# A change to a kernel

A Trainium2 kernel in raw Bass. Each change is traced through the code before it is run; then its result is given, and at the end why.

## The inputs

From the reference program:

~~~python
kernel_name = 'mk_seq_postln_d1_jaxref_r8_fb465f'
_drawn_inputs = setup_inputs
def setup_inputs(seed: int=0):
    np.random.seed(seed)
    _w = jnp.asarray
    def _L0_attn_setup():
        import jax, jax.numpy as jnp
        import numpy as np
        HEADS = 16
        DIM_HEAD = 64
        HEIGHT = 16
        KERNEL = 5
        DILATION = 1
        ALPHA = 32 ** 2
        def stable_softmax(t, axis=-1, alpha=ALPHA):
            t = t / alpha
            t = t - jax.lax.stop_gradient(jnp.max(t, axis=axis, keepdims=True))
            return jax.nn.softmax(t * alpha, axis=axis)
        key = jax.random.key(seed)
        ks = jax.random.split(key, 5)
        b, n, dim = (4, 4097, 128)
        inner = HEADS * DIM_HEAD
        x = jax.random.normal(ks[0], (b, n, dim), dtype=jnp.float32)
        w_qkv = jax.random.normal(ks[1], (dim, 3 * inner), dtype=jnp.float32) * dim ** (-0.5)
        w_out = jax.random.normal(ks[2], (inner, dim), dtype=jnp.float32) * inner ** (-0.5)
        b_out = jax.random.normal(ks[3], (dim,), dtype=jnp.float32) * 0.02
        w_th = jax.random.normal(ks[4], (HEADS, HEADS), dtype=jnp.float32) * HEADS ** (-0.5)
        return {'x': x, 'w_qkv': w_qkv, 'w_out': w_out, 'b_out': b_out, 'w_th': w_th}
    _L0_attn_in = _L0_attn_setup()
    def _L0_ffn_setup():
        import jax, jax.numpy as jnp
        import numpy as np
        EPS = 1e-08
        def _ternary_linear(x, w):
            alpha = jnp.mean(jnp.abs(w))
            w_t = jnp.sign(w) * (jnp.abs(w) > 0.5 * alpha).astype(w.dtype)
            w_q = w + jax.lax.stop_gradient(w_t - w)
            d = x.shape[-1]
            rms = jnp.sqrt(jnp.sum(x * x, axis=-1, keepdims=True)) / jnp.sqrt(jnp.asarray(d, x.dtype))
            x_norm = x / (rms + EPS)
            return jnp.einsum('bsd,fd->bsf', x_norm, w_q)
        key = jax.random.key(seed)
        k1, k2, k3 = jax.random.split(key, 3)
        d_model, d_ff = (128, 512)
        B, S = (4, 512)
        x = jax.random.normal(k1, (B, S, d_model), dtype=jnp.float32)
        w_up = jax.random.normal(k2, (d_ff, d_model), dtype=jnp.float32) * 0.02
        w_down = jax.random.normal(k3, (d_model, d_ff), dtype=jnp.float32) * 0.02
        return {'x': x, 'w_up': w_up, 'w_down': w_down}
    _L0_ffn_in = _L0_ffn_setup()
    _d = {'L0_attn_x': _L0_attn_in['x'], 'L0_attn_w_qkv': _L0_attn_in['w_qkv'], 'L0_attn_w_out': _L0_attn_in['w_out'], 'L0_attn_b_out': _L0_attn_in['b_out'], 'L0_attn_w_th': _L0_attn_in['w_th'], 'L0_ffn_w_up': _L0_ffn_in['w_up'], 'L0_ffn_w_down': _L0_ffn_in['w_down']}
    _x0 = _d['L0_attn_x']
    _d['L0_attn_x'] = jax.random.normal(jax.random.fold_in(jax.random.key(seed), 1), (2, 1024, 128), dtype=_x0.dtype)
    del _x0
    return _d
def setup_inputs(seed=0):
    import zlib
    import numpy as np
    out = dict(_drawn_inputs(seed))
    spreads = {}
    factors = {'L0_attn_b_out': 2.782}
    for name, (base, spread) in spreads.items():
        noise = np.random.default_rng([zlib.crc32(name.encode()), seed]).standard_normal(out[name].shape)
        drawn = base * np.exp(spread * noise) if base else spread * noise
        out[name] = jnp.asarray(drawn.astype(out[name].dtype))
    for name, factor in factors.items():
        out[name] = (out[name] * factor).astype(out[name].dtype)
    return out
~~~

## The kernel

This version passes the check below. Parts that the changes do not touch are left out, as marked.

~~~python
import concourse.bass as bass
from concourse import mybir
from contextlib import ExitStack
F32 = mybir.dt.float32
F32R = mybir.dt.float32r
BF16 = mybir.dt.bfloat16
ALU = mybir.AluOpType
ACT = mybir.ActivationFunctionType
AX = mybir.AxisListType
RADD = bass.bass_isa.ReduceOp.add
B, N, D = 2, 1024, 128
H, DH = 16, 64
INNER = H * DH
FF = 512
P = 128
BLK = 16
SEG = BLK + 1
WIN = 3 * SEG - 1
PITCH = 64
IL = 8
ITER_TOK = 512
ITERS = B * N // ITER_TOK
IBLK = ITER_TOK // BLK
CHUNK = 256
CBLK = CHUNK // BLK
CPAIR = CBLK // 2
STEP_BLK = 4
SLOTS = IBLK // STEP_BLK
TILES = 2 * STEP_BLK
NEG = -float(2.0 ** 100)
LEAD = 2 * BLK
SCALE = float(DH) ** -0.5
EPS_LN, EPS_RMS = 1e-5, 1e-8
TPI = ITER_TOK // P
CT = CHUNK // P
CHUNKS = B * N // CHUNK
# ... lines 37 to 42 stand in the diff
    ctx = ExitStack()
    with ctx:
        def sb(name, shape, dt=F32):
            return ctx.enter_context(nc.sbuf_tensor(name, shape, dt))
        def sem(name):
            return ctx.enter_context(nc.semaphore(name))
        ident = sb("ident", [P, P])
        sel = sb("sel", [P, P], BF16)
        mask = sb("mask", [P, TILES * WIN], BF16)
        sel8 = sb("sel8", [P, IL])
        wth8 = sb("wth8", [P, H])
        kron = sb("kron", [P, P])
        zrow = sb("zrow", [LEAD, P])
        ones = sb("ones", [P, P])
        x0T = sb("x0T", [P, B])
        tsum = sb("tsum", [P, 8])
        v0T = sb("v0T", [P, 8 * B])
        exps = sb("exps", [P, 2, CT])
        eps_ln = sb("eps_ln", [P, 2, CT])
        b_sb = sb("b_sb", [P, 1])
        Gh = sb("Gh", [P, H, P], F32R)
        Gl = sb("Gl", [P, H, P], F32R)
        Mh = sb("Mh", [P, H, P], F32R)
        Ml = sb("Ml", [P, H, P], F32R)
        bosT = sb("bosT", [P, B])
        wuT = sb("wuT", [P, FF], F32R)
        wdT = sb("wdT", [P, FT, P], F32R)
        xTh = sb("xTh", [P, 3 * ITER_TOK], F32R)
        xTl = sb("xTl", [P, 3 * ITER_TOK], F32R)
        xT17 = sb("xT17", [P, ITERS, IBLK + 2, SEG])
        xw = [sb(f"xw{i}", [P, CPAIR, 2, P], F32R) for i in range(2)]
        raw = sb("raw", [P, CPAIR, P])
        xr = [sb("xr", [P, CT, P]), raw[:, 0:CT, :]]
        attnS = sb("attnS", [P, CHUNK])
        res = sb("res", [P, CT, P])
        x1n = [sb(f"x1n{i}", [P, CT, P]) for i in range(2)]
        x1Th = sb("x1Th", [P, CHUNK], F32R)
        x1Tl = sb("x1Tl", [P, CHUNK], F32R)
        gT, gTh, gTl = [sb("gT", [P, FT, CHUNK])], [sb("gTh", [P, FT, CHUNK], F32R)], [sb("gTl", [P, FT, CHUNK], F32R)]
        dS = sb("dS", [P, CHUNK])
        y2 = [sb(f"y2_{i}", [P, CT, P]) for i in range(2)]
# ... lines 84 to 134 left out
        bank = [ctx.enter_context(nc.psum_tensor(f"bank{i}", [P, 512], F32)) for i in range(8)]
        S_BANK, F_BANK, Y_BANK, T_BANK, C_BANK, O_BANK = 0, [1, 3], [2, 3], 4, [5, 6], 7
# ... lines 137 to 152 left out
        s_C, s_CTh, s_CTl = map(sem, ("s_C", "s_CTh", "s_CTl"))
# ... lines 154 to 159 left out
        f_dn, f_dS, f_back, f_hss, f_hroot, f_hden, f_weight, f_floor, f_y2, f_st2, f_agg2, f_var2, f_rstd2, f_out = map(sem, (
            "f_dn", "f_dS", "f_back", "f_hss", "f_hroot", "f_hden", "f_weight", "f_floor", "f_y2", "f_st2", "f_agg2", "f_var2",
            "f_rstd2", "f_out"))
        f_ss, f_shift2, f_out7 = map(sem, ("f_square_sum", "f_shift2", "f_out_last"))
# ... lines 164 to 192 left out
        def need(eng, semaphore, count):
            if count > 0:
                eng.wait_ge(semaphore, count)
        def pieces(I, par):
            n = 0
            for q in range(2):
                for a in range(3):
                    s0 = 1 + (I % 2) * ITER_TOK + par * CHUNK + BLK * (q + a - 2)
                    n += 2 if s0 < 1 or s0 + CHUNK > N else 1
            n += (I % 2 and par) + 2 * (I % 2 == 0 and par == 0)
            return n
        def landed(c):
            return 16 * sum(pieces(*divmod(d, 2)) for d in range(c + 1))
        def row_parts(n):
            return 4 if n % 4 == 3 else 1
        def rows_done(n):
            return 16 * sum(row_parts(m) for m in range(n + 1))
        def own(n):
            return n - 4 if n >= CHUNKS - 2 else n % 2
        def stored(n):
            return 16 * sum(row_parts(m) for m in range(n + 1) if own(m) == own(n))
        def o_parts(s):
            if s < 28:
                return [divmod(s - O_LAG, 4)] if s >= O_LAG else []
            return {28: [(5, 1), (5, 2)], 29: [(5, 3)], 30: [(6, 0)], 31: []}[s]
        FIRST = [11 + 4 * n for n in range(5)] + [30]
        def ffn(s):
            return [(n, s - first) for n, first in enumerate(FIRST) if -1 <= s - first < (9, 9, 9, 9, 5, 1)[n]]
        UP_BANK = {5: (0, 2), 6: (0, 2), 7: (6, 5)}
        AT_BANK = {7: 5}
        XT_BANK = {5: 4, 7: 5}
        DN_BANK = {5: 4, 6: 3, 7: 0}
        def up_bank(n, t):
            return bank[UP_BANK.get(n, F_BANK)[t]]
        def at_bank(n):
            return bank[AT_BANK.get(n, F_BANK[1])]
        def xt_bank(n):
            return bank[XT_BANK.get(n, F_BANK[1])]
        def dn_bank(n):
            return bank[DN_BANK.get(n, F_BANK[0])]
# ... lines 233 to 239 stand in the diff
            return gT[0] if n < 4 else gT[2] if n % 2 else gsq
        def gset(n):
            return {5: 2, 6: 1}.get(n, 0)
        def heads(i):
            return [8 * (i // 2) + i % 2 + 2 * k for k in range(4)]
        def pair(b):
            return heads(b // 2)[2 * (b % 2):2 * (b % 2) + 2]
        def Y_first(b):
            a, c = pair(b)
            return Yb[0][:, :, :].rearrange("p t (h i) -> p h t i", i=IL)[:, a:c + 1:2]
        def Y_out(b, chunk_par, h0):
            return Yb[chunk_par][:, :, IL * h0:IL * h0 + 2 * IL].rearrange("p t (h i) -> p h t i", i=IL)
        def ct_view(buf, sc, q):
            v = buf[:, :, :].rearrange("p h (r q s) -> p h r q s", q=2, s=BLK)
            return v[:, :, 2 * sc:2 * sc + 2, q, :].rearrange("p h r s -> p r h s")
        def c_view(s, q):
            return c_bank(s, q)[:, :].rearrange("p (r h s) -> p r h s", r=2, s=BLK)
        def f32(ap):
            return ap.bitcast(F32)
        block = ctx.enter_context(nc.Block())
        @block.sync
        def _(sp):
            def wk_load(half):
                cols = slice(512 * half, 512 * half + 512)
                sp.dma_start(w_sb[1][:, cols], w_qkv[:, INNER:2 * INNER][:, cols]).then_inc(s_wqk[2 + half], 16)
            def x_load(b):
                t0 = b * (NT // B)
                if b == 0:
                    wk_load(0)
                sp.dma_start(xq[:, t0:t0 + TPI, :], x[b, 1:1 + ITER_TOK, :].rearrange("(m p) c -> p m c", p=P)).then_inc(s_xq[2 * b], 16)
                if b == 0:
                    wk_load(1)
                    sp.dma_start(w_sb[2][:, :], w_qkv[:, 2 * INNER:3 * INNER]).then_inc(s_wv, 16)
                sp.dma_start(xq[:, t0 + TPI:t0 + 7, :], x[b, 1 + ITER_TOK:897, :].rearrange("(m p) c -> p m c", p=P)).then_inc(s_xq[2 * b + 1], 16)
                sp.dma_start(xq[0:112, t0 + 7, :], x[b, 897:1009, :]).then_inc(s_xq[2 * b + 1], 16)
                sp.dma_start(xq[112:127, t0 + 7, :], x[b, 1009:1024, :]).then_inc(s_xq[2 * b + 1], 16)
            x_load(0)
            sp.dma_start(wo_sb[:, :, :], w_out.rearrange("(t p) n -> p t n", p=P)).then_inc(s_wout, 16)
            def window(I, par):
                b = I // 2
# ... lines 280 to 318 left out
            def residual_rows(n):
                if n < CHUNKS - 1:
                    need(sp, f_res, n)
# ... lines 322 to 362 left out
        def _(pool):
# ... lines 364 to 391 left out
            def rows_high(c):
                pool.wait_ge(s_raw, landed(c))
                need(pool, s_C, 8 * (c - 1))
# ... lines 395 to 408 left out
            def variance_roots(n):
                pool.wait_ge(f_vin, n + 1)
                need(pool, f_ratio, n - 1)
                tt(roots[n % 2][:, :, :], var_in[n % 2][:, :, :], exps[:, 1, :].unsqueeze(1).broadcast_to([P, 2, CT]),
                   ALU.pow).then_inc(f_roots, 1)
            def hidden_low(n, t):
                pool.wait_ge(f_gh, 2 * n + t + 1)
                need(pool, f_dn, n)
# ... lines 417 to 421 left out
            def last_root(n):
                pool.wait_ge(f_var2, n + 1)
                need(pool, f_out, CT * (n - 1))
                tt(rstd2[n % 2][:, :], var2[:, :], exps[:, 0, :], ALU.pow).then_inc(f_rstd2, 1)
            for s in range(STEPS):
                for n, k in ffn(s):
# ... lines 428 to 433 left out
                for n, k in ffn(s):
# ... lines 435 to 453 left out
        def _(act):
# ... lines 455 to 495 left out
            def ct_hi(s):
                if s % 4 == 0:
                    need(act, s_O, s // 4 - 1)
                for q in range(2):
                    act.wait_ge(s_C, 2 * s + 1 + q)
                    copy(ct_view(CTh[s // 4 % 2], s % 4, q), c_view(s, q)).then_inc(s_CTh, 1)
            def at_hi(s):
                act.wait_ge(s_T, s + 1)
                copy(AT[:, 0, :], bank[T_BANK][:, :]).then_inc(s_ATh, 1)
            def y_out(s, b):
                if s < STEPS - 4:
                    if s % 4 == 0 and b == 0:
                        need(act, s_S, s)
                    part = 8 + 2 * s + b
                    act.wait_ge(s_Y, part + 1)
                    copy(Y_out(b, part // 8 % 2, 2 * (part % 8)),
                         bank[y_bank(s, b)][:, :].rearrange("p (h t i) -> p h t i", h=2, i=IL)).then_inc(s_Ye, 1)
            def stage(n):
                need(act, f_aT, n)
# ... lines 515 to 520 left out
                    act.wait_ge(s_O, n + 1)
                    add_bias(attnS[:, 0:CHUNK - 1], bank[O_BANK][:, 0:CHUNK - 1]).then_inc(f_stage, 1)
            def x1_hi(n):
                act.wait_ge(f_xT, n + 1)
                need(act, f_up, 2 * n)
                copy(x1Th[:, :], xt_bank(n)[:, 0:CHUNK]).then_inc(f_xTh, 1)
            def gelu(n, t):
                act.wait_ge(f_up, 2 * n + t + 1)
                if n < 5:
                    need(act, f_ss, n)
                elif n == 7:
                    act.wait_ge(f_gl, 10)
                nc.scalar.activation(gT[gset(n)][:, 2 * t:2 * t + 2, :], up_bank(n, t)[:, :].rearrange("p (f c) -> p f c", f=2),
                                     ACT.Gelu).then_inc(f_gelu, 1)
            def hidden_high(n, t):
                act.wait_ge(f_gelu, 2 * n + t + 1)
                need(act, f_dn, {5: 0, 6: 0, 7: 5}.get(n, n))
                o = slice(2 * t, 2 * t + 2)
                copy(gTh[gset(n)][:, o, :], gT[gset(n)][:, o, :]).then_inc(f_gh, 1)
            def squares(n, t):
                act.wait_ge(f_gelu, 2 * n + t + 1)
                o = slice(2 * t, 2 * t + 2)
                if n < 4:
                    act.wait_ge(f_gl, 2 * n + t + 1)
                elif n == 5:
                    act.wait_ge(f_gl, 12)
                elif n > 5:
                    act.wait_ge(f_ss, n - 1)
                nc.scalar.activation(squared(n)[:, o, :], gT[gset(n)][:, o, :], ACT.Square).then_inc(f_sum, 1)
            def down_out(n):
                act.wait_ge(f_dn, n + 1)
                need(act, f_back, n)
                copy(dS[:, :], dn_bank(n)[:, 0:CHUNK]).then_inc(f_dS, 1)
            def result(n):
                act.wait_ge(f_shift2, n + 1)
                for i in range(CT):
                    nc.scalar.activation(y2[own(n)][:, i, :], y2[own(n)][:, i, :], ACT.Identity, scale=rstd2[n % 2][:, i:i + 1],
                                         bias=shift2[n % 2][:, i:i + 1]).then_inc(f_out, 1)
            for s in range(STEPS):
                if s == LAG + 1:
# ... lines 561 to 580 stand in the diff
                for n, k in ffn(s):
                    if k == -1:
                        stage(n)
# ... lines 584 to 608 stand in the diff
            hidden_high(4, 1)
            squares(4, 0)
            squares(4, 1)
            gelu(5, 0)
            gelu(5, 1)
            hidden_high(5, 0)
            hidden_high(5, 1)
            result(3)
            x1_hi(6)
            squares(5, 0)
            stage(7)
            gelu(6, 0)
            gelu(6, 1)
            hidden_high(6, 0)
            hidden_high(6, 1)
            down_out(4)
            squares(5, 1)
            down_out(5)
            squares(6, 0)
            squares(6, 1)
            x1_hi(7)
            down_out(6)
            gelu(7, 0)
            hidden_high(7, 0)
            gelu(7, 1)
            hidden_high(7, 1)
            squares(7, 0)
            squares(7, 1)
            down_out(7)
            result(4)
            result(5)
            result(6)
            act.wait_ge(f_out7, 2)
            flat = out.rearrange("b n c -> (b n) c")
            t0 = B * N - P + 1
            act.dma_start(flat[t0:t0 + 112, :], y2[own(7)][0:112, 1, :]).then_inc(f_store[own(7)], 16)
            act.dma_start(flat[t0 + 112:B * N, :], y2[own(7)][112:P - 1, 1, :]).then_inc(f_store[own(7)], 16)
            act.dma_start(flat[B * N - N:B * N - N + 1, :], y2[own(7)][P - 1:P, 1, :]).then_inc(f_store[own(7)], 16)
        @block.vector
        def _(dve):
# ... lines 649 to 717 left out
            def ct_lo(s):
                for q in range(2):
                    dve.wait_ge(s_CTh, 2 * s + 1 + q)
                    v.tensor_tensor(ct_view(CTl[s // 4 % 2], s % 4, q), c_view(s, q),
                                    ct_view(f32(CTh[s // 4 % 2][:, :, :]), s % 4, q), ALU.subtract).then_inc(s_CTl, 1)
            def at_lo(s):
                dve.wait_ge(s_ATh, s + 1)
                v.tensor_tensor(AT[:, 1, :], bank[T_BANK][:, :], f32(AT[:, 0, :]),
                                ALU.subtract).then_inc(s_ATl, 1)
            def shift(s):
                k = s % 2
                scores = bank[S_BANK][:, 0:TILES * WIN].rearrange("p (t w) -> p t w", w=WIN)
                dve.wait_ge(s_S, s + 1)
                v.tensor_reduce(mx[k][:, :], scores, AX.X, ALU.max).then_inc(s_max, 1)
                dve.wait_ge(s_max, s + 1)
                v.tensor_tensor(E[k][:, :, 0:WIN], scores, mx[k][:, :].unsqueeze(2).broadcast_to([P, TILES, WIN]),
                                ALU.subtract).then_inc(s_sub, 1)
# ... lines 735 to 740 left out
            def residual(n):
                dve.wait_ge(f_aT, n + 1)
                dve.wait_ge(s_xr[n == 7], rows_done(n) if n < 7 else 16 * row_parts(n))
                need(dve, f_x1n, CT * n)
# ... lines 745 to 753 left out
                need(dve, f_roots, n - 1)
# ... lines 755 to 762 left out
            def up_input(n):
                dve.wait_ge(f_scales, n + 1)
                if n < CHUNKS - 2:
                    need(dve, f_y2, CT * (n - 1))
# ... lines 767 to 773 left out
            def hidden_high(n, t):
                dve.wait_ge(f_gelu, 2 * n + t + 1)
                need(dve, f_dn, n)
                o = slice(2 * t, 2 * t + 2)
                v.tensor_copy(gTh[gset(n)][:, o, :], gT[gset(n)][:, o, :]).then_inc(f_gh, 1)
            def hidden_low(n, t):
                dve.wait_ge(f_gh, 2 * n + t + 1)
                need(dve, f_dn, {5: 0, 6: 0, 7: 5}.get(n, n))
                o = slice(2 * t, 2 * t + 2)
                v.tensor_tensor(gTl[gset(n)][:, o, :], gT[gset(n)][:, o, :], f32(gTh[gset(n)][:, o, :]), ALU.subtract).then_inc(f_gl, 1)
            def hidden_sum(n):
                dve.wait_ge(f_ss, n + 1)
                need(dve, f_hroot, n)
                v.tensor_scalar(hss[:, :], ss_bank(n)[:, CHUNK:CHUNK + CT], 1.0 / FF, None, ALU.mult).then_inc(f_hss, 1)
            def second_sum(n):
                dve.wait_ge(f_hroot, n + 1)
                dve.wait_ge(f_back, n + 1)
                dve.wait_ge(f_ratio, n + 1)
                v.scalar_tensor_tensor(out=weight[:, :], in0=hroot[:, :], scalar=EPS_RMS, in1=ratio[:, n % 4, :],
                                       op0=ALU.add, op1=ALU.mult).then_inc(f_weight, 1)
                v.tensor_scalar(hden[:, :], hroot[:, :], EPS_RMS, None, ALU.add).then_inc(f_hden, 1)
                dve.wait_ge(f_weight, n + 1)
                need(dve, f_store[own(n)], stored(n) - 16 * row_parts(n))
                for i in range(CT):
                    v.scalar_tensor_tensor(out=y2[own(n)][:, i:i + 1, :], in0=x1n[own(n)][:, i:i + 1, :],
                                           scalar=weight[:, i:i + 1], in1=dn_bank(n)[:, P * i:P * i + P].unsqueeze(1),
                                           op0=ALU.mult, op1=ALU.add).then_inc(f_y2, 1)
                dve.wait_ge(f_hden, n + 1)
                v.scalar_tensor_tensor(out=floor[:, :], in0=hden[:, :], scalar=EPS_LN, in1=hden[:, :],
                                       op0=ALU.mult, op1=ALU.mult).then_inc(f_floor, 1)
            def second_norm(n):
                for i in range(CT):
                    dve.wait_ge(f_y2, CT * n + 1 + i)
                    v.bn_stats(st2[:, i, :], y2[own(n)][:, i, :]).then_inc(f_st2, 1)
                dve.wait_ge(f_st2, CT * (n + 1))
                for i in range(CT):
                    v.bn_aggr(mv2[n % 2][:, i, :], st2[:, i, :]).then_inc(f_agg2, 1)
                dve.wait_ge(f_agg2, CT * (n + 1))
                need(dve, f_rstd2, n)
                dve.wait_ge(f_floor, n + 1)
                v.tensor_tensor(var2[:, :], mv2[n % 2][:, :, 1], floor[:, :], ALU.add).then_inc(f_var2, 1)
            def result_shift(n):
                dve.wait_ge(f_rstd2, n + 1)
                need(dve, f_out, CT * (n - 1))
                v.scalar_tensor_tensor(out=shift2[n % 2][:, :], in0=mv2[n % 2][:, :, 0], scalar=-1.0, in1=rstd2[n % 2][:, :],
                                       op0=ALU.mult, op1=ALU.mult).then_inc(f_shift2, 1)
            def result(n):
                dve.wait_ge(f_rstd2, n + 1)
                for i in range(CT):
                    v.tensor_scalar(y2[own(n)][:, i, :], y2[own(n)][:, i, :], mv2[n % 2][:, i, 0:1], rstd2[n % 2][:, i:i + 1],
                                    ALU.subtract, ALU.mult).then_inc(f_out7, 1)
            dve.wait_ge(s_eps, 1)
            for s in range(STEPS):
                for n, k in ffn(s):
                    if k == 2:
# ... lines 829 to 849 stand in the diff
                        second_norm(n)
                    if k == 0 and n == 5:
                        residual(n)
                if s == STEPS - 1:
                    input_scale(5)
                    up_input(5)
                if s < 2:
                    absolute_sum(s)
                if s == 2:
                    below(0)
                if s == 3:
                    ternary(0)
                if 4 <= s < O_LAG:
                    fills(IN_STEP[s - 1][-1:])
                total(s)
                for n, k in ffn(s):
                    if k == 5 and n < 3:
                        second_sum(n)
                    if k == 7:
                        result_shift(n)
                if s < 2:
                    fills(IN_STEP[s])
                if s == 2:
                    below(1)
                    mix_weights()
                if s == 3:
                    ternary(1)
                if s == 4:
                    fills(IN_STEP[4][:1])
                if s == 6:
                    fills(IN_STEP[6][-1:])
                for n, k in ffn(s):
                    if k == 0 and n < 5:
# ... lines 883 to 892 stand in the diff
            hidden_low(4, 0)
            hidden_low(4, 1)
            input_scale(6)
            up_input(6)
            hidden_low(5, 0)
            hidden_low(5, 1)
            x1_lo(6)
            residual(7)
            hidden_low(6, 0)
            hidden_low(6, 1)
            input_scale(7)
            hidden_sum(4)
            up_input(7)
            second_sum(4)
            x1_lo(7)
            hidden_sum(5)
            second_norm(4)
            second_sum(5)
            hidden_sum(6)
            hidden_low(7, 0)
            second_norm(5)
            hidden_low(7, 1)
            result_shift(4)
            second_sum(6)
            hidden_sum(7)
            second_norm(6)
            result_shift(5)
            second_sum(7)
            second_norm(7)
            result_shift(6)
            result(7)
        @block.tensor
        def _(pe):
            mm = nc.tensor.matmul
            def split3(o, wh, wl, rh, rl, start=True, stop=True, **k):
                mm(o, wh, rh, start=start, stop=False, **k)
                mm(o, wh, rl, start=False, stop=False, **k)
                return mm(o, wl, rh, start=False, stop=stop, **k)
            def y_part(bk, chunk_cols, hs):
                for n, h in enumerate(hs):
# ... lines 933 to 986 left out
                        pe.wait_ge(s_ones, 1)
                        ins = mm(bnk[:, 0:2], ones[:, :], tsum[:, 0:2], start=True, stop=True)
                    elif kind == "v0":
                        pe.wait_ge(s_x0T, 16 * B)
                        for k in range(8):
                            for lo in range(0, P, 32):
                                c = P * k + lo
                                ins = mm(bnk[lo:lo + 32, 2 * k:2 * k + 2], w_sb[2][:, c:c + 32], x0T[:, :],
                                         start=True, stop=True)
                    elif kind == "bos":
                        pe.wait_ge(s_evd, read_no("D", "v0", 0))
                        for k in range(8):
                            for lo in range(0, P, 32):
                                ins = mm(bnk[lo:lo + 32, 0:2], wo_sb[:, k, lo:lo + 32], v0T[:, 2 * k:2 * k + 2],
                                         start=(k == 0), stop=(k == 7), skip_group_check=True)
                    ins.then_inc(s_fill, 1)
            pe.wait_ge(s_ident, 1)
            for i in range(16):
                nc.tensor.transpose(bank[7][:, 0:P], ident[:, :], ident[:, :])
            fills(FILLS)
            for b in range(8):
                if b % 2 == 0:
                    pe.wait_ge(s_eva, read_no("A", "g", b // 2))
                    pe.wait_ge(s_evd, read_no("D", "g", b // 2))
                if b >= 2:
                    pe.wait_ge(s_Ye, b - 1)
                y_part(Y_BANK[b % 2], slice(0, CHUNK), pair(b))
                if b % 2 == 1:
                    fills(BETWEEN[b // 2])
            pe.wait_ge(s_evd, read_no("D", "x", 1))
            pe.wait_ge(s_keys, 1)
            pe.wait_ge(s_zero, 2)
            pe.wait_ge(s_mask, MASKS)
            pe.wait_ge(s_sel, 1)
            def transposes(s):
                pe.wait_ge(s_norm, s + 1)
                need(pe, s_ATl, s)
                for r in range(2):
                    for f in range(2):
                        o = bank[T_BANK][:, 256 * r:256 * r + 256].rearrange("p (h s) -> p h s", s=BLK)
                        k = 4 * r + 2 * f
# ... lines 1028 to 1034 stand in the diff
                j, I = s % SLOTS, s // SLOTS
                for tile in range(TILES):
                    r, f, q = tile // 4, tile // 2 % 2, tile % 2
                    blk = STEP_BLK * j + 2 * r + q
                    ytile = 2 * (blk % CBLK) + f
                    keys = xT17[:, I, :, :].rearrange("p u s -> p (u s)")[:, SEG * blk:SEG * blk + WIN]
# ... lines 1041 to 1046 stand in the diff
                    late = slice(2 * SEG - 1, WIN)
                    ins = mm(bank[S_BANK][:, 0:TILES * WIN].rearrange("p (t w) -> p t w", w=WIN)[:, :, late], sel[:, :],
                             mask[:, :].rearrange("p (t w) -> p t w", w=WIN)[:, :, late],
                             start=False, stop=True, skip_group_check=True)
# ... lines 1051 to 1058 stand in the diff
                    pe.wait_ge(s_xwl, s // 4 + 1)
                for r in range(2):
                    m, col = 2 * (s % 4) + r, slice(256 * r, 256 * r + 256)
                    for n, (a, c) in enumerate(((0, 0), (1, 0), (0, 1))):
                        ins = []
                        for q in range(2):
                            row = slice(64 * q, 64 * q + WIN)
                            ins.append(mm(c_bank(s, q)[:, col], xw[s // 4 % 2][row, m, c, :], AT[row, a, col],
                                          start=(n == 0), stop=(n == 2)))
                for i in ins:
                    i.then_inc(s_C, 1)
            def o_part(n, p):
                if p == 0:
                    pe.wait_ge(s_CTl, 8 * (n + 1))
                    need(pe, f_stage, n)
                for h in range(4 * p, 4 * p + 4):
                    ins = split3(bank[O_BANK][:, 0:CHUNK], Mh[:, h, :], Ml[:, h, :], CTh[n % 2][:, h, :], CTl[n % 2][:, h, :],
                                 start=(h == 0), stop=(h == H - 1))
                if p == 3:
                    ins.then_inc(s_O, 1)
            def attn_back(n):
                pe.wait_ge(f_stage, n + 1)
                if n < 5:
                    need(pe, f_gelu, 2 * n)
                elif n == 6:
                    pe.wait_ge(f_gelu, 10)
                for i in range(CT):
                    ins = nc.tensor.transpose(at_bank(n)[:, P * i:P * i + P], attnS[:, P * i:P * i + P], ident[:, :])
                ins.then_inc(f_aT, 1)
            def x1_T(n):
                pe.wait_ge(f_x1n, CT * (n + 1))
                for i in range(CT):
                    ins = nc.tensor.transpose(xt_bank(n)[:, P * i:P * i + P], x1n[own(n)][:, i, :], ident[:, :])
                ins.then_inc(f_xT, 1)
            def up(n, t):
                if n < 5 and t == 0:
                    need(pe, f_y2, CT * n)
                if n == 4 and t == 1:
                    pe.wait_ge(f_res, 6)
                if n == 6:
                    pe.wait_ge(f_gelu, 11 + t)
                pe.wait_ge(f_xTl, n + 1)
                for f in range(2):
                    o = up_bank(n, t)[:, CHUNK * f:CHUNK * f + CHUNK]
                    w = wuT[:, P * (2 * t + f):P * (2 * t + f) + P]
                    mm(o, w, x1Th[:, :], start=True, stop=False)
                    ins = mm(o, w, x1Tl[:, :], start=False, stop=True)
                ins.then_inc(f_up, 1)
            def down(n):
                o = dn_bank(n)[:, 0:CHUNK]
                for k in range(FT):
                    pe.wait_ge(f_gl, 2 * n + k // 2 + 1)
                    mm(o, wdT[:, k, :], gTh[gset(n)][:, k, :], start=(k == 0), stop=False)
                    ins = mm(o, wdT[:, k, :], gTl[gset(n)][:, k, :], start=False, stop=(k == FT - 1))
                ins.then_inc(f_dn, 1)
            def down_back(n):
                pe.wait_ge(f_dS, n + 1)
                for i in range(CT):
                    ins = nc.tensor.transpose(dn_bank(n)[:, P * i:P * i + P], dS[:, P * i:P * i + P], ident[:, :])
                ins.then_inc(f_back, 1)
            def square_sum(n):
                pe.wait_ge(f_sum, 2 * n + 2)
                need(pe, f_hss, n)
                for i in range(CT):
                    for t in range(FT):
                        for lo in range(0, P, 32):
                            ins = mm(ss_bank(n)[lo:lo + 32, CHUNK + i:CHUNK + i + 1],
                                     squared(n)[:, t, P * i + lo:P * i + lo + 32], ones[:, 0:1],
                                     start=(t == 0), stop=(t == FT - 1), skip_group_check=True)
                ins.then_inc(f_ss, 1)
            def keep_busy(bk, count):
                for i in range(count):
                    mm(bank[bk][:, 0:CHUNK], wuT[:, 0:P], wuT[:, 0:CHUNK], start=True, stop=True)
            def queries(s, b):
                if s < STEPS - 4:
                    pe.wait_ge(s_Ye, 8 + 2 * s + b - (s == 0))
# ... lines 1135 to 1148 stand in the diff
                for n, k in ffn(s):
                    if k == 5:
                        down_back(n)
                    if k == 0:
                        attn_back(n)
# ... lines 1154 to 1165 stand in the diff
                    o_part(*part)
# ... lines 1167 to 1183 stand in the diff
            o_part(6, 3)
            attn_back(6)
            o_part(7, 0)
            up(5, 0)
            up(5, 1)
            o_part(7, 1)
            o_part(7, 2)
            x1_T(6)
            o_part(7, 3)
            up(6, 0)
            up(6, 1)
            attn_back(7)
            down(4)
            down(5)
            down_back(4)
            square_sum(4)
            down(6)
            down_back(5)
            x1_T(7)
            square_sum(5)
            down_back(6)
            up(7, 0)
            up(7, 1)
            square_sum(6)
            keep_busy(2, 5)
            down(7)
            square_sum(7)
            down_back(7)
_INS = ["L0_attn_x", "L0_attn_w_qkv", "L0_attn_w_out", "L0_attn_b_out", "L0_attn_w_th", "L0_ffn_w_up", "L0_ffn_w_down"]
def kernel(**inputs):
    import numpy as np
    import concourse.bacc as bacc
    from concourse.bass_utils import run_bass_kernel_spmd
    nc = bacc.Bacc("TRN2", target_bir_lowering=False, num_devices=1)
    arrays, args = {}, []
    for name in _INS:
        a = np.ascontiguousarray(inputs[name])
        arrays[f"in_{name}"] = a
        args.append(nc.dram_tensor(f"in_{name}", a.shape, mybir.dt.from_np(a.dtype), kind="ExternalInput").ap())
    out = nc.dram_tensor("out", (B, N, D), F32, kind="ExternalOutput").ap()
# ... lines 1224 to 1227 left out
~~~

## The check

Each version is built for the chip and then run in the instruction-level simulator with its race detector on. The run must end, and the outputs must be finite and agree with the reference within bounds. A version can fail by a data race, a semaphore race, a deadlock, NaN or inf, wrong values, a read of memory that it has not written, or a refusal by the build. The simulator fills memory that was never written with NaN and refuses most reads of bytes that still belong to an earlier tile. The race detector takes semaphore waits and drains, with what follows from them, as order. Queue order serves between TensorE's matmuls and transposes, except in the row-tile case below; on another engine it does not order a compute instruction's write after an earlier compute instruction's read, whatever the distance. It also counts as data races, when nothing orders them, two engines on one PSUM bank and 32-partition quadrant, reads included; two matmuls from different row tiles of one tiling mode into one bank and quadrant; and two Pool instructions in which different Q7 cores both read or both write the same 16 partitions, the cores being counted from each operand's start partition. A wait on an engine's compute instruction covers its earlier compute instructions. Most reads of SBUF or PSUM bytes last written under another tensor's name are refused, padding included.

## Change 1, to the kernel above

~~~diff
--- before.py
+++ after.py
@@ -37,6 +37,7 @@
 STEPS = CHUNKS * 4
 LAG = 2
 O_LAG = 7
+TURN = 7
 NT = B * N // P
 FT = FF // P
 def attention_ffn(nc, x, w_qkv, w_out, b_out, w_th, w_up, w_down, out, pt_rows):
@@ -233,7 +234,7 @@
         def ss_bank(n):
             return bank[O_BANK] if n >= 5 else dn_bank(n)
         def c_bank(s, q):
-            return bank[(0, 2)[q] if s == 30 else C_BANK[q]]
+            return bank[(0, 2)[q] if s == 31 else C_BANK[q]]
         def y_bank(s, b):
             return Y_BANK[b if s == 0 else 0]
         def squared(n):
@@ -561,20 +562,33 @@
                     act.wait_ge(s_pt, 32)
                 if s == FIRST[0] - 1:
                     act.wait_ge(s_small, 32)
-                if s > LAG:
+                if LAG < s <= TURN:
                     ct_hi(s - LAG - 1)
-                if 0 < s < O_LAG:
+                if 0 < s < TURN:
                     y_out(s, 0)
-                if s >= LAG:
+                if LAG <= s <= TURN:
                     at_hi(s - LAG)
-                if s == 0 or s >= O_LAG:
+                if s == 0 or s == TURN:
                     y_out(s, 0)
-                if s < O_LAG:
+                if s >= TURN:
+                    ct_hi(s - 2)
+                    at_hi(s - 1)
+                if s > TURN:
+                    y_out(s, 0)
+                if s < TURN:
                     y_out(s, 1)
+                for n, k in ffn(s):
+                    if k == 4 and n < 4:
+                        squares(n, 0)
+                        squares(n, 1)
                 e = E[s % 2][:, :, 0:WIN]
                 act.wait_ge(s_sub, s + 1)
                 nc.scalar.activation(e, e, ACT.Exp).then_inc(s_exp, 1)
-                if s >= O_LAG:
+                for n, k in ffn(s):
+                    if k == 2 and n < 4:
+                        gelu(n, 0)
+                        gelu(n, 1)
+                if s >= TURN:
                     y_out(s, 1)
                 if s < len(IN_STEP):
                     fills(IN_STEP[s])
@@ -584,25 +598,18 @@
                 for n, k in ffn(s):
                     if k == 4 and n < 4:
                         down_out(n)
-                        squares(n, 0)
-                        squares(n, 1)
                     if k == 1:
                         x1_hi(n)
                     if k == 3 and n < 4:
                         hidden_high(n, 0)
                         hidden_high(n, 1)
-                    if k == 2 and n < 4:
-                        gelu(n, 0)
-                        gelu(n, 1)
                     if k == 8 and n < 3:
                         result(n)
-            at_hi(30)
-            ct_hi(29)
+            ct_hi(30)
+            at_hi(31)
             gelu(4, 0)
-            at_hi(31)
-            ct_hi(30)
+            ct_hi(31)
             gelu(4, 1)
-            ct_hi(31)
             x1_hi(5)
             stage(6)
             hidden_high(4, 0)
@@ -829,21 +836,26 @@
                         x1_lo(n)
                 if s == LAG + 1:
                     dve.wait_ge(s_pt, 32)
-                if s > LAG:
+                if LAG < s <= TURN:
                     ct_lo(s - LAG - 1)
-                if s >= LAG:
+                if LAG <= s <= TURN:
                     at_lo(s - LAG)
-                for n, k in ffn(s):
-                    if k == 5 and n == 3:
+                if s > TURN:
+                    ct_lo(s - 2)
+                shift(s)
+                if s == TURN:
+                    ct_lo(s - 2)
+                for n, k in ffn(s):
+                    if k == 5:
+                        dve.wait_ge(f_back, n + 1)
                         hidden_sum(n)
+                if s >= TURN:
+                    at_lo(s - 1)
                 for n, k in ffn(s):
                     if k == 1:
                         input_scale(n)
                         up_input(n)
-                shift(s)
-                for n, k in ffn(s):
-                    if k == 5 and n < 3:
-                        hidden_sum(n)
+                for n, k in ffn(s):
                     if k == 5 and n == 3:
                         second_sum(n)
                     if k == 6 and n == 3:
@@ -883,10 +895,8 @@
                         residual(n)
                     if k == 6 and n < 3:
                         second_norm(n)
-            at_lo(30)
-            ct_lo(29)
+            ct_lo(30)
             at_lo(31)
-            ct_lo(30)
             ct_lo(31)
             x1_lo(5)
             residual(6)
@@ -1028,7 +1038,7 @@
                         ins = nc.tensor.transpose(o[:, :, IL * f:IL * f + IL],
                                                   E[s % 2][:, k:k + 2, :].rearrange("p t w -> p (t w)"), ident[:, :])
                 ins.then_inc(s_T, 1)
-            def scores(s):
+            def scores(s, sums=()):
                 need(pe, s_sub, s)
                 if s % 4 == 0:
                     pe.wait_ge(s_Ye, 2 * s + 8)
@@ -1041,6 +1051,9 @@
                     for lo in range(0, P, 32):
                         mm(bank[S_BANK][lo:lo + 32, WIN * tile:WIN * tile + WIN], Yb[s // 4 % 2][:, ytile, lo:lo + 32], keys,
                            start=(tile == 0), stop=False, skip_group_check=True)
+                for n in sums:
+                    pe.wait_ge(f_dS, n + 1)
+                    square_sum(n)
                 if s % (2 * SLOTS) == 0:
                     ins = mm(bank[S_BANK][:, 0:TILES * WIN], sel[:, :], mask[:, :], start=False, stop=True, skip_group_check=True)
                 else:
@@ -1051,8 +1064,8 @@
                 ins.then_inc(s_S, 1)
             def c_part(s):
                 pe.wait_ge(s_ATl, s + 1)
-                need(pe, s_CTl, 60 if s == 31 else 2 * s if s < 30 else 0)
-                if s == 30:
+                need(pe, s_CTl, 2 * s if s < 31 else 0)
+                if s == 31:
                     pe.wait_ge(s_sub, STEPS)
                     pe.wait_ge(s_Ye, 64)
                 if s % 4 == 0:
@@ -1135,14 +1148,18 @@
                     c = (s // 4 + 1) % 6
                     y_part(y_bank(s, b), slice(c * CHUNK, c * CHUNK + CHUNK), (4 * (s % 4) + 2 * b, 4 * (s % 4) + 2 * b + 1))
             for s in range(STEPS):
-                if 0 < s < O_LAG:
+                if 0 < s < TURN:
                     queries(s, 0)
                 if s == LAG:
                     pe.wait_ge(s_eva, read_no("A", "p", 2))
                     pe.wait_ge(s_evd, read_no("D", "p", 3))
-                if s >= LAG:
+                if LAG <= s <= TURN:
                     transposes(s - LAG)
-                scores(s)
+                if s > TURN:
+                    c_part(s - 2)
+                scores(s, [n for n, k in ffn(s) if k == 5])
+                if s > TURN:
+                    transposes(s - 1)
                 if s == FIRST[0]:
                     pe.wait_ge(s_evd, read_no("D", "x", 3))
                     pe.wait_ge(s_eva, read_no("A", "t", 1))
@@ -1154,12 +1171,11 @@
                     if k == 2 and n < 4 or k == 4 and n == 4:
                         up(n, 0)
                         up(n, 1)
-                if s == 0 or s >= O_LAG:
+                if s == 0 or s >= TURN:
                     queries(s, 0)
-                for n, k in ffn(s):
-                    if k == 5:
-                        square_sum(n)
-                if s == O_LAG:
+                if s == TURN:
+                    c_part(s - 2)
+                    transposes(s - 1)
                     pe.wait_ge(s_eva, read_no("A", "m", 3))
                     pe.wait_ge(s_evd, read_no("D", "m", 3))
                 for part in o_parts(s):
@@ -1167,17 +1183,17 @@
                 for n, k in ffn(s):
                     if k == 4 and n < 4:
                         down(n)
+                queries(s, 1)
+                for n, k in ffn(s):
                     if k == 1:
                         x1_T(n)
-                queries(s, 1)
                 if s < len(IN_STEP):
                     fills(IN_STEP[s])
-                if s >= LAG:
+                if LAG <= s < TURN:
                     c_part(s - LAG)
-            transposes(30)
-            o_part(6, 1)
             c_part(30)
             transposes(31)
+            o_part(6, 1)
             o_part(6, 2)
             c_part(31)
             x1_T(5)
~~~

### Trace

1. The diff, hunk by hunk.
 - Constants: adds `TURN = 7`.
 - `c_bank`: banks 0 and 2 pass from c_part(30) to c_part(31).
 - ACT: from step 7, `ct_hi(s-2)` and `at_hi(s-1)` lead. `squares` moves before Exp, and `gelu` goes right after it. The tail is shortened.
 - DVE: from step 8, `ct_lo(s-2)`, `shift(s)`, `at_lo(s-1)`. `hidden_sum` now sits after a new `f_back` wait, and `input_scale`/`up_input` come after shift. The tail is shortened.
 - PE `scores`: takes `sums`, with an `f_dS` wait and `square_sum` inside. `c_part` waits are renumbered for 31.
 - PE loop: `c_part(s-2)`, `scores(s)`, `transposes(s-1)`; `x1_T` follows `queries(s,1)`; new tail.

2. Is each step index covered once?
 - PE transposes: steps 2..7 give 0..5, step 7 also gives 6, steps 8..31 give 7..30, the tail gives 31.
 - PE c_part: steps 2..6 give 0..4, step 7 gives 5, steps 8..31 give 6..29, the tail gives 30 and 31.
 - ACT ct_hi: steps 3..7 give 0..4, step 7 also 5, steps 8..31 give 6..29, then 30 and 31.
 - ACT at_hi: steps 2..7 give 0..5, step 7 also 6, then up to 30, the tail 31.
 - DVE ct_lo and at_lo match these, so the semaphore counts stay aligned.

3. AT has one buffer and `at_hi` waits only `s_T`. Can it overwrite AT before c_part has read it? PE issues c_part(s-2) before transposes(s-1) in every step from 8. Step 7 runs transposes(5), c_part(5), transposes(6), and the tail runs c_part(30), transposes(31). The Trainium skill states that MATMULs complete in program order, so `s_T` covers the read. `at_lo` follows through `s_ATh`. For T_BANK, `need(pe, s_ATl, s)` in transposes holds the rewrite.

4. E[s%2]: shift(s) overwrites what transposes(s-2) read. transposes(s-2) now runs in PE step s-1, and step 7 has transposes(5) before scores(7). `dve.wait_ge(s_S, s + 1)` therefore covers it.

5. Step 7 cycle check.
 - PE: transposes(5), scores(7), queries(7,0), c_part(5), transposes(6).
 - ACT: ct_hi(4), at_hi(5), y_out(7,0), ct_hi(5), at_hi(6), Exp(7).
 - DVE: ct_lo(4), at_lo(5), shift(7), ct_lo(5), at_lo(6).
 - c_part(5) wants `s_ATl` 6 and `s_CTl` 10, both posted before shift(7). queries(7,0) wants `s_Ye` 22, from y_out(6,1). It proceeds.

6. Middle step 10. ct_hi(8) is first here and `need(act, s_O, 1)` wants o_part(0,3), which PE issues in step 10. Does PE reach it without ACT step 10?
 - c_part(8) needs `s_ATl` 9 (DVE step 9) and `s_CTl` 16 (ct_lo(7), step 9).
 - scores(10) needs `s_sub` 10.
 - transposes(9) needs `s_norm` 10, from step 9's softmax.
 - queries(10,0) needs `s_Ye` 28 from y_out(9,1).
 - None is ACT step 10 work, so o_part(0,3) issues. At step 30, ct_hi(28) needs `s_O` 6, and o_part(5,3) is in step 29.
 - o_part(1,0) at 11 needs `s_CTl` 16, met in step 9.

7. `square_sum` within scores, at s = 16, 20, 24, 28 for n = 0..3; n = 4 never has k = 5.
 - It writes bank 1, columns 256 and 257, while the scores group is open in bank 0. Its `start` clears has_written bits only in bank 1, where down(n) is finished. Score sums survive.
 - ACT's `down_out` reads bank 1, and `pe.wait_ge(f_dS, n + 1)` ends that read first.
 - At s = 16, f_dS 1 and f_sum 2 come from ACT step 15, and `f_hss` 0 is free. At 28, f_hss 3 comes from step 24.
 - down_back(n) then writes bank 1 while hidden_sum could read it, but `dve.wait_ge(f_back, n + 1)` precedes hidden_sum. The next PE write there is up(n+1,0), held by `f_y2`.

8. Does that f_back wait close a loop? In step 16 PE runs scores, transposes(15), down_back(0). These need norm(15), at_lo(14) and down_out(0), all step 15 work. DVE then takes at_lo(15) and input_scale(1). x1_T(1), later on PE, needs up_input's product, and nothing DVE does before that waits on x1_T(1). second_sum(3) still precedes total(28) as before. Its f_hroot is posted by unprinted code, but hidden_sum(3) depends on nothing later than down_back(3).

9. `squares` before Exp, at s = 15: it waits `f_gl` 1 and 2. hidden_low on Pool needs only `f_gh` (ACT step 14) and `f_dn`. It writes gT[0] in place, and f_gl follows both the high and low reads of each half. If Pool placed hidden_low behind step 15's normalisation, Exp(15) would wait on itself. Those Pool lines are left out, so this stays open.

10. gelu at k = 2 (s = 13): Exp(13) is done, and PE's up(0) precedes queries(13,1). up needs `f_xTl` from x1_lo at the head of DVE step 13. gelu(1) needs f_ss 1, given at step 16 against its use at 17. It closes.

11. c_part(8) now heads step 10 and waits `s_xwl` 3. It formerly ended that step. `rows_high(2)` needs `s_C` 8, i.e. c_part(3) in step 5, so early issue is possible. The Pool position is again unprinted; were it after step 10's normalisation, scores(10) would be blocked.

12. Tail banks.
 - c_part(30) uses banks 5 and 6 with `s_CTl` 60, met by ct_lo(29) in step 31.
 - c_part(31) uses banks 0 and 2 after `s_sub` 32 and `s_Ye` 64; y_out parts end at 63, giving 64.
 - up(5,0) writes bank 0 and up(5,1) bank 2. o_part(7,0) before them waits `s_CTl` 64, so both reads of c_part(31)'s result are done.
 - attn_back(7) into bank 5 follows the same wait.
 - x1_T(5) into bank 4 follows c_part(31)'s `s_ATl` 32.
 - ACT's ct_hi(30), at_hi(31), gelu(4,0), ct_hi(31) and DVE's ct_lo(30), at_lo(31), ct_lo(31) match PE's order. gelu(4,0) needs up(4), in step 31, with f_res 6 from step 30.

13. Does attn_back(5), s = 30, hit x1_lo(4) still reading bank 3? c_part(28) before it waits `s_ATl` 29, whose at_lo(28) follows x1_lo(4) in DVE step 29. Ordered. Operands and dtypes are unchanged, so legality is untouched.

14. Weighing: no printed line leaves an access unordered or a wait unmet. The riskiest new access is square_sum in bank 1 beside down_out and hidden_sum, closed by the new `f_dS` and `f_back` waits. The residual risk is a deadlock through unprinted Pool order (steps 9 and 11). The forecast is a pass.

Verdict before the run: it passes the check (chance of passing: 82 in 100).

### Result

The version passed the check. It also gave the right result on a Trainium2 chip.

## Why change 1 passed

A near version failed with a data race:

~~~text
PsumBankConflict: PSUM bank conflict (core 0): DVE READ(bank1) and the earlier PE WRITE(bank1) both use PSUM bank 1, partitions 0-31, and nothing orders them: the earlier instruction is PE instruction #1386 and engine DVE is only synchronized with PE instructions through #1379.
Prior Instruction I-3646 :  PE Matmult out=[dt.float32@bank1_set+128:[[512, 128], [1, 128]]] in=[dt.float32@ident_set:[[128, 128], [1, 128]], dt.float32@dS_set+128:[[256, 128], [1, 128]]] start_tensor_calc=True stop_tensor_calc=True is_transpose=True tile_size=(128, 128) tile_position=(0, 0)  update:S[f_back]++1
[cut]
~~~

From that version to this one:

~~~diff
--- before.py
+++ after.py
@@ -843,10 +843,11 @@
                 if s > TURN:
                     ct_lo(s - 2)
-                for n, k in ffn(s):
-                    if k == 5:
-                        hidden_sum(n)
                 shift(s)
                 if s == TURN:
                     ct_lo(s - 2)
+                for n, k in ffn(s):
+                    if k == 5:
+                        dve.wait_ge(f_back, n + 1)
+                        hidden_sum(n)
                 if s >= TURN:
                     at_lo(s - 1)
~~~

The change moves `square_sum(n)` into `scores`, ahead of `down_back(n)` on PE. For n = 0..3 both write bank 1: the sums in columns 256 and 257, the transposes of `dS` in columns 0 to 255. Formerly `down_back(n)` was issued first, so the wait on `f_ss` in `hidden_sum` also covered the transposes. With the new order `f_ss` says nothing about them, and DVE's read of the sums can meet PE's later write in the same bank.

In this version `dve.wait_ge(f_back, n + 1)` stands before `hidden_sum(n)`, after `shift(s)`. The near version called `hidden_sum(n)` before `shift(s)` without that wait. Its message names a DVE read of bank1 and a PE transpose with input `dS_set+128` that updates `f_back`: the last transpose of `down_back`. The DVE instruction is not named, but `second_sum` reads bank 1 only behind its own `f_back` wait, and the lines that differ move and guard `hidden_sum` alone, so it is the `tensor_scalar` of `hidden_sum`. DVE was synchronized only through PE instruction #1379, while the transpose is #1386.

The deciding rule, that two engines may not use one bank and quadrant unordered, comes from the message. The Trainium skill's PSUM page agrees, disjoint columns included, and reports colliding reads returning wrong data. The near version on a chip: not run.

The trace in hindsight. The forecast was right. Step 7 decided it: it places `down_back(n)` in bank 1 beside `hidden_sum`'s read and closes the pair with `dve.wait_ge(f_back, n + 1)`, the line the near version lacks. It does not say that `f_ss` covered the transposes under the old order. Step 8 rightly asks whether that wait closes a loop.

No step that bears on the verdict is false. Step 1 is loose in one place: at step 7 ACT's `ct_hi(s-2)` and `at_hi(s-1)` do not lead, since `ct_hi(4)`, `at_hi(5)` and `y_out(7,0)` come first, as step 5 lists; they lead from step 8. The counts hold when redone: `square_sum` at steps 16, 20, 24 and 28, `s_Ye` 22, 28 and 64, `s_CTl` 10, 16, 60 and 64.

Steps 8, 9 and 11 rest partly on left-out code: who posts `f_hroot`, and where Pool places `hidden_low` and the lines behind `s_xwl`. The pass settles that no deadlock arises there.

To carry over. When a change reorders two PE writers of one PSUM bank, check each reader that waits only on the writer now issued first: its semaphore no longer covers the other, even at disjoint columns, and that pair needs an order of its own, such as a wait by the reader on that one too, or a wait by PE for the read before that write.
